# A change to a kernel

A Trainium2 kernel in raw Bass. Each change is traced through the code before it is run; then its result is given, and at the end why.

## The inputs

From the reference program:

~~~python
kernel_name = 'mk_seq_preln_d1_jaxref_r8_34bab7'
~~~

The reference program's inputs, by name, type and shape:

~~~text
L0_attn_x: float32 [2, 2048, 128]
L0_attn_in_W: float32 [128, 128]
L0_attn_in_b: float32 [128]
L0_attn_log_dt: float32 [128]
L0_attn_C: float32 [128, 32, 2]
L0_attn_log_A_real: float32 [128, 32]
L0_attn_A_imag: float32 [128, 32]
L0_attn_D_skip: float32 [128]
L0_attn_glu_W: float32 [256, 128]
L0_attn_glu_b: float32 [256]
L0_attn_out_W: float32 [128, 128]
L0_attn_out_b: float32 [128]
L0_ffn_router_w: float32 [128, 14]
L0_ffn_rms_w: float32 [14, 128]
L0_ffn_w1: float32 [14, 128, 256]
L0_ffn_w2: float32 [14, 256, 128]
L0_ffn_rms_w_s: float32 [2, 128]
L0_ffn_w1_s: float32 [2, 128, 256]
L0_ffn_w2_s: float32 [2, 256, 128]
~~~

## The kernel

This version passes the check below. Parts that the changes do not touch are left out, as marked.

~~~python
from contextlib import ExitStack
import numpy as np
import concourse.bass as bass
from concourse import mybir
F32 = mybir.dt.float32
U32 = mybir.dt.uint32
ALU = mybir.AluOpType
ACT = mybir.ActivationFunctionType
AX = mybir.AxisListType
P = 128
LN_EPS = 1e-5
RMS_EPS = 1.1920929e-07
# ... lines 13 to 19 left out
def build_kernel(nc, x, in_w, in_b, log_dt, c_par, log_a, a_imag, d_skip, glu_w, glu_b,
                 out_w, out_b, router_w, rms_w, w1, w2, rms_ws, w1s, w2s, out):
    B, L, D = x.shape
    N = a_imag.shape[1]
    NT = B * L // P
    NC = L // P
    NPAIR = D // 2
    NG, HG = 4, D // 4
    PG = HG // 2
# ... lines 29 to 41 left out
    ROW = D + 2
    NOWHERE = 1 << 20
    CH = NT // 4
# ... lines 45 to 48 left out
    HALF = NC // 2
    assert SH_FIRST + SH_LOOP * LOOPS == NT
    assert (NBLK - STEP) % UNROLL == 0 and (B, L, D, N) == (2, 2048, 128, 32) and (E, ES, HID) == (14, 2, 256)
    ctx = ExitStack()
    with ctx:
        def sb(name, shape, dt=F32):
            return ctx.enter_context(nc.sbuf_tensor(name, shape, dt))
        def sem(name):
            return ctx.enter_context(nc.semaphore(name))
        bank = [ctx.enter_context(nc.psum_tensor(f"bank{i}", [P, 512], F32)) for i in range(8)]
        x_sb = sb("x_sb", [P, NT, D])
        xn = sb("xn", [P, NT, D])
        xnT = sb("xnT", [P, 2, 512])
        u = sb("u", [P, D, NT])
        v1 = sb("v1", [P, D, 2, N])
# ... lines 64 to 71 stand in the diff
        rnd = area[:, 12288:13312]
# ... lines 73 to 81 stand in the diff
        y_sb = xn
        w1_sb = v1_flat[:, 4096:8192].rearrange("p (e m) -> p e m", e=EA)
        w2_sb = v1_flat[:, 0:4096].rearrange("p (e c d) -> p e c d", e=EA, c=HC)
        h0T = v2_flat[:, 0:4096]
        yT = v2_flat[:, 4096:5120].rearrange("p (z m) -> p z m", z=2)
        aT = v2_flat[:, 5120:6144].rearrange("p (z m) -> p z m", z=2)
        sg = v2_flat[:, 6144:7168].rearrange("p (z m) -> p z m", z=2)
        ga = v2_flat[:, 7168:8192].rearrange("p (z m) -> p z m", z=2)
        hx = area[:, 0:NT * 2 * ROW].rearrange("p (i k c) -> p i k c", i=NT, k=2)
# ... lines 91 to 97 left out
        which = u_flat[:, 960:960 + 8 * TILES].bitcast(U32).rearrange("p (i n) -> p i n", i=TILES)
        esum, bsum = [u_flat[0:1, 1024 + 128 * i:1024 + 128 * i + LOADS] for i in range(2)]
        xs = area[:, NT * 2 * ROW:NT * 2 * ROW + UNROLL * ROW].rearrange("p (z c) -> p z c", z=UNROLL)
        xsT = area[:, 9880:10264].rearrange("p (z c) -> p z c", z=3)
        act_sb = area[:, 10264:11032].rearrange("p (z c) -> p z c", z=3)
        yb = area[:, 11032:11032 + STEP * D].rearrange("p (z c) -> p z c", z=STEP)
        ysh = area[:, 11800:12824].rearrange("p (z e m) -> p z e m", z=2, e=ES * HC)
        wc = v2_flat[:, 5120:8192].rearrange("p (z w c) -> p z w c", z=STEP, w=2)
        yl = area[:, 0:8192].rearrange("p (i m) -> p i m", i=NT)
        ident = sb("ident", [P, P])
# ... lines 108 to 118 stand in the diff
        z33 = sb("z33", [P, N + 1])
        r33 = sb("r33", [P, N + 1])
# ... lines 121 to 134 left out
        den = sb("den", [P, N])
        t = [sb(f"t{i}", [P, N]) for i in range(8)]
# ... lines 137 to 147 stand in the diff
        roots = sb("roots", [P, CH, 2, 4])
        shift = sb("shift", [P, CH, 4])
        glubh = sb("glubh", [P, 1])
        rs0 = sb("rs0", [P, NT])
        rs1 = sb("rs1", [P, NT])
        rstd = sb("rstd", [P, NT])
        nmr = sb("nmr", [P, NT])
        rs2 = sb("rs2", [P, NT])
        rs1p = sb("rs1p", [P, NT])
# ... lines 157 to 171 left out
        pos = sb("pos", [P, 2, NT], U32)
        etab = sb("etab", [P, NBLK + STEP], U32)
        btab = sb("btab", [P, LOADS], U32)
        ptab = sb("ptab", [P, E], U32)
# ... lines 176 to 182 stand in the diff
        b_in = sem("b_in")
        const_ready = sem("const_ready")
        pool_step = sem("pool_step")
        dve_step = sem("dve_step")
        act_step = sem("act_step")
        ab_ready = sem("ab_ready")
        ab_out = sem("ab_out")
        abb_in = [sem(f"abb_in{g}") for g in range(NG)]
        abb_used = sem("abb_used")
        turns_ready = sem("turns_ready")
        psin_ready = sem("psin_ready")
# ... lines 194 to 202 stand in the diff
        xnT_ready = sem("xnT_ready")
        u_ps = sem("u_ps")
        u_ready = sem("u_ready")
        r0_ready = sem("r0_ready")
        mag_ready = sem("mag_ready")
# ... lines 208 to 217 stand in the diff
        lw_act = sem("lw_act")
        cbig_ready = sem("cbig_ready")
        cbig_zero = sem("cbig_zero")
        k_ps = sem("k_ps")
        k_ready = sem("k_ready")
        kp_out = [sem(f"kp_out{g}") for g in range(NG)]
# ... lines 224 to 232 stand in the diff
        y_ps = sem("y_ps")
        yq_ready = sem("yq_ready")
# ... lines 235 to 241 left out
        rms_ready = sem("rms_ready")
# ... lines 243 to 285 left out
        def table_product(engine, g, r):
            return engine.tensor_tensor(v1[:, g * HG:(g + 1) * HG, r], mag[:, g].rearrange("p (h n) -> p h n", h=HG),
                                        trig[g][:, r].rearrange("p (h n) -> p h n", h=HG), ALU.mult)
        def weigh_states(engine, link, b, lo, hi):
            c = slice(NC * b + lo, NC * b + hi)
            shape = [P, 2, NX, hi - lo]
            engine.tensor_tensor(mul1[:, :, :, c], lw[:, 1:3, :].unsqueeze(3).broadcast_to(shape), st[:, :, :, c], ALU.mult)
            link(engine.tensor_tensor(mul2[:, :, :, c], lw[:, 5, :].unsqueeze(1).unsqueeze(3).broadcast_to(shape),
                                      st[:, ::-1, :, c], ALU.mult))
            return engine.tensor_tensor(mul1[:, :, :, c], mul1[:, :, :, c], mul2[:, :, :, c], ALU.add)
        def state_copy(k, r, b, lo, hi):
            m, e = k // 2, k % 2
            return (s_bd[64 * e + 32 * r:64 * e + 32 * r + 32, m::2, e, NC * b + lo + 1:NC * b + hi + 1],
                    mul1[32 * k:32 * k + 32, r, :, NC * b + lo:NC * b + hi])
# ... lines 300 to 303 left out
        def _(sp):
# ... lines 305 to 308 left out
            def load_x(g):
                sp.dma_start(x_sb[:, 8 * g:8 * g + 8, :], x_tok[:, 8 * g:8 * g + 8, :]).then_inc(x_in[g], 16)
# ... lines 311 to 313 left out
            sp.dma_start(ab_dram.ap(), ab[:].rearrange("p a n -> p (a n)")).then_inc(ab_out, 16)
            sp.wait_ge(ab_out, 16)
# ... lines 316 to 337 stand in the diff
            sp.dma_start(w1_sb[:, 0:E], w1.rearrange("e p m -> p e m")).then_inc(ew_in, 16)
            sp.dma_start(w1_sb[:, E:EA], w1s.rearrange("e p m -> p e m")).then_inc(ew_in, 16)
# ... lines 340 to 345 left out
            for e in range(E):
                r = sp.value_load(ptab[0:1, e:e + 1], min_val=0, max_val=(NULL - 1) * P)
                sp.dma_start(xs_dram.ap()[bass.ds(r, P), :], xinit[:]).then_inc(pads_out, 16)
            sp.wait_ge(pads_out, 16 * (E + 1))
            xs_rows = xs_dram.ap().rearrange("(b p) c -> p b c", p=P)
            def load_rows(n, z0, routed=None):
                _, places = nc.values_load_multi_w_load_instructions(
                    btab[0:1, bass.ds(n, 4)], engines=[mybir.EngineType.SP], min_val=0, max_val=NULL)
                if routed is not None:
                    sp.wait_ge(rows_out, routed)
                for z, r in enumerate(places, z0):
                    sp.dma_start(xs[:, z, :], xs_rows[:, bass.ds(r, 1), :]
                                 .rearrange("p b c -> p (b c)")).then_inc(xs_in[z], 16)
            for z in range(0, UNROLL, 4):
                load_rows(z, z, 16 * 2 * NT if z == 0 else None)
# ... lines 361 to 370 left out
            for c in range(CH):
                rows = slice(4 * c, 4 * c + 4)
                sp.wait_ge(sum_ready, c + 1)
                sp.dma_start(out_tok[:, rows], x_sb[:, rows]).then_inc(out_done, 16)
# ... lines 375 to 378 left out
        def _(pool):
            g_ = nc.gpsimd
            steps = [0]
            def link(ins):
                steps[0] += 1
                ins.then_inc(pool_step, 1)
                pool.wait_ge(pool_step, steps[0])
            link(g_.memset(ident[:], 0.0))
            link(g_.affine_select(out=ident[:], in_=ident[:], compare_op=ALU.not_equal, fill=1.0,
                                  base=0, pattern=[[-1, P]], channel_multiplier=1))
            link(g_.memset(exch[:], 0.0))
            link(g_.affine_select(out=exch[:], in_=exch[:], compare_op=ALU.not_equal, fill=1.0,
                                  base=-(P - 1), pattern=[[1, P]], channel_multiplier=1))
# ... lines 392 to 406 stand in the diff
            link(ts(em[:], ey[:], 1.0 / FACT[9], None, ALU.mult))
            for k in (8, 7, 6, 5, 4, 3, 2, 1):
# ... lines 409 to 424 left out
            tt(er[:], er[:], tS[:], ALU.subtract)
# ... lines 426 to 429 left out
            link(tt(gr[:], gr[:], tmp[:], ALU.subtract))
# ... lines 431 to 440 left out
            link(tt(cb[:], cb[:], tmp[:], ALU.subtract))
            ts(q2[:, 0, :], er[:], 2.0, None, ALU.mult)
            link(ts(q2[:, 1, :], cb[:], -2.0, None, ALU.mult))
            tt(er[:], q2[:, 0, :], lr[:], ALU.mult)
            tt(tS[:], q2[:, 1, :], li[:], ALU.mult)
            tt(cb[:], q2[:, 0, :], li[:], ALU.mult)
            link(tt(tmp[:], q2[:, 1, :], lr[:], ALU.mult))
            tt(q1[:, 2, :], er[:], tS[:], ALU.add)
            tt(q1[:, 3, :], cb[:], tmp[:], ALU.subtract)
# ... lines 450 to 457 stand in the diff
            g_.iota(iota_e[:], pattern=[[1, E]], base=0, channel_multiplier=0, allow_small_or_imprecise_dtypes=True)
            g_.iota(region[:], pattern=[[RB * P, E]], base=0, channel_multiplier=0,
# ... lines 460 to 469 stand in the diff
                g_.tensor_tensor(x_sb[:, rows], x_sb[:, rows], outb_bc[:].unsqueeze(1).broadcast_to([P, 8, D]),
                                 ALU.add).then_inc(r0_ready, 1)
            pool.wait_ge(yq_ps, 8)
            ids = hx[:, :, :, D:D + 1].bitcast(U32).rearrange("p i k o -> p i (k o)")
            g_.iota(ids, pattern=[[2, NT], [1, 2]], base=0, channel_multiplier=2 * NT).then_inc(ids_ready, 1)
            pool.wait_ge(t0_ps, NG)
            g_.iota(seen[:, :, 0], pattern=[[RB, E]], base=0, channel_multiplier=0, allow_small_or_imprecise_dtypes=True)
            link(g_.memset(first, 1.0))
            g_.memset(first[:, :, 0:1], 0.0).then_inc(iota_ready, 1)
            pool.wait_ge(ids_ready, 1)
            for c in range(CH):
                pool.wait_ge(hx_ready, c + 1)
                pool.wait_ge(pos_ready, c + 1)
                for i in range(TILES * c, TILES * c + TILES):
                    for k in range(2):
                        pool.indirect_dma_start(out=xs_dram.ap(), out_offset=bass.IndirectOffsetOnAxis(ap=pos[:, k, i:i + 1], axis=0),
# ... lines 486 to 488 left out
            def send_block(z):
                pool.indirect_dma_start(out=y_dram.ap(), out_offset=bass.IndirectOffsetOnAxis(ap=ybi[:, z:z + 1].bitcast(U32), axis=0),
# ... lines 491 to 495 left out
            with pool.Fori(0, LOOPS) as it:
                for z in range(UNROLL):
                    pool.wait_ge(yb_ready, it * UNROLL + (STEP + z + 1 + 2))
                    g_.sem_inc(pool_turn, 1)
                    send_block(z % STEP)
        @block.vector
        def _(dve):
            v = nc.vector
            steps = [0]
            def link(ins):
# ... lines 506 to 511 stand in the diff
            link(v.tensor_scalar(q33[:], z33[:], -(MAGIC + 127.0), None, ALU.add))
            link(v.scalar_tensor_tensor(out=r33[:], in0=q33[:], scalar=-LN2_HI, in1=p33[:], op0=ALU.mult, op1=ALU.add))
# ... lines 514 to 522 left out
            v.engine_nop().then_inc(ab_ready, 1)
# ... lines 524 to 527 left out
            link(v.tensor_tensor(fr[:], fr[:], frq[:], ALU.subtract))
# ... lines 529 to 533 left out
            def ln_stats(g):
                dve.wait_ge(x_in[g], 16)
# ... lines 536 to 547 stand in the diff
                link(v.scalar_tensor_tensor(out=y0, in0=y1, scalar=1.68191391, in1=y0, op0=ALU.add, op1=ALU.mult))
                link(v.tensor_tensor(y1, ve[:], y0, ALU.mult))
                link(v.tensor_tensor(y1, y1, y0, ALU.mult))
                link(v.tensor_scalar(y2, y1, 0.375, -1.25, ALU.mult, ALU.add))
                link(v.tensor_tensor(y2, y2, y1, ALU.mult))
                link(v.scalar_tensor_tensor(out=rstd[:], in0=y2, scalar=1.875, in1=y0, op0=ALU.add, op1=ALU.mult))
# ... lines 554 to 564 stand in the diff
                    dve.wait_ge(mag_ready, g - 1)
                f = abb[g][:, :, N:2 * N]
                rv = rnd.rearrange("p (h n) -> p h n", h=HG)
                arg = trig[g][:, 1].rearrange("p (h n) -> p h n", h=HG)
                link(v.tensor_scalar(rv, f, srow[:, 0:1], MAGIC, ALU.mult, ALU.add))
                link(v.tensor_scalar(rnd, rnd, -MAGIC, None, ALU.add))
                ins = v.scalar_tensor_tensor(out=arg, in0=f, scalar=srow[:, 0:1], in1=rv,
                                             op0=ALU.mult, op1=ALU.subtract)
                link(ins)
                v.tensor_scalar(trig[g][:, 0].bitcast(U32), trig[g][:, 1].bitcast(U32), 0x7FFFFFFF, None,
                                ALU.bitwise_and).then_inc(arg_ready, 1)
# ... lines 576 to 648 stand in the diff
            li_b = lw[:, 3:5, :].unsqueeze(3).broadcast_to([P, 2, NX, B])
            for j in range(1, NC - 1):
# ... lines 651 to 656 left out
                if j == HALF - 1:
                    for b in range(B):
                        weigh_states(v, link, b, 0, HALF).then_inc(mul_ready, 1)
# ... lines 660 to 666 stand in the diff
                        dst, src = state_copy(k, r, b, HALF, NC - 1)
                        last = v.tensor_copy(dst, src)
# ... lines 669 to 679 left out
            def over_experts(a):
                return a.unsqueeze(2).broadcast_to([P, TILES, E])
            after, nb, cnb, wgt = [x_[:] for x_ in e14]
# ... lines 683 to 686 left out
            def need(step):
                dve.wait_ge(dve_step, step)
            def chunk_step(c, r):
                norm, routes = c < CH, 0 <= r < CH
                if norm:
                    k = slice(TILES * c, TILES * c + TILES)
                    src, y0, tmp, root = vars2[:, c], root0[:, c], roott[:, c], roots[:, c]
# ... lines 694 to 710 left out
                if norm:
# ... lines 712 to 715 left out
                    v.engine_nop().then_inc(x2_ready, 1)
                if routes:
# ... lines 718 to 720 left out
                    v.tensor_tensor(lgm, lg, over_experts(best[:, :, 0]), ALU.subtract).then_inc(lg_ready, 1)
# ... lines 722 to 794 left out
                if routes:
                    need(a)
                    v.tensor_tensor(hx[:, kr, 1, D + 1], hx[:, kr, 0, D + 1], e2[:], ALU.mult).then_inc(pos_ready, 1)
# ... lines 798 to 807 left out
            def add_shared(u_, from_bank):
                dve.wait_ge(so_ps, u_ + 1)
                row = x_sb[:, bass.ds(u_, 1), :].rearrange("p i d -> p (i d)")
                v.tensor_tensor(row, bank[from_bank][:, 0:D], row, ALU.add).then_inc(so_added, 1)
# ... lines 812 to 830 left out
            v.engine_nop().then_inc(btab_ready, 1)
            dve.wait_ge(o_ps, CH)
            v.engine_nop().then_inc(yb_ready, 2)
            def fetch_weights(at, z):
                r = dve.value_load(etab[0:1, bass.ds(at, 1)], min_val=0, max_val=(E - 1) * HID)
                v.tensor_copy(wc[:, z % STEP], v1_flat.rearrange("p (w m) -> p w m", w=2)[:, :, bass.ds(r, HID)]).then_inc(wc_ready, 1)
# ... lines 837 to 842 left out
            def finish_block(n, z):
# ... lines 844 to 846 left out
                v.tensor_copy(ybi[:, z:z + 1].bitcast(U32), xs[:, row, D:D + 1].bitcast(U32))
                v.tensor_scalar(yb[:, z], bank[4 + z % 2][:, 0:D], xs[:, row, D + 1:D + 2], None,
# ... lines 849 to 858 left out
            for c in range(CH):
                rows = slice(4 * c, 4 * c + 4)
                dve.wait_ge(y_in[c], 16)
                link(v.tensor_tensor(x_sb[:, rows], x_sb[:, rows], yl[:, rows, 0:D], ALU.add))
                v.tensor_tensor(x_sb[:, rows], x_sb[:, rows], yl[:, rows, D:2 * D], ALU.add).then_inc(sum_ready, 1)
        @block.scalar
        def _(act):
            a = nc.scalar
            steps = [0]
            def link(ins):
                steps[0] += 1
                ins.then_inc(act_step, 1)
                act.wait_ge(act_step, steps[0])
            act.dma_start(wnat[:, 0, :], in_w).then_inc(w_in, 16)
            act.dma_start(wnat[:, 1:3, :], glu_w.rearrange("(c p) h -> p c h", p=P)).then_inc(w_in, 16)
            act.dma_start(wnat[:, 3, :], out_w).then_inc(w_in, 16)
            act.dma_start(inb_bc[:], in_b.partition_broadcast(P)).then_inc(b_in, 16)
            act.dma_start(outb_bc[:], out_b.partition_broadcast(P)).then_inc(b_in, 16)
            act.dma_start(glub[:], glu_b.rearrange("(c p) -> p c", p=P), allow_slow_non_contiguous=True).then_inc(b_in, 16)
# ... lines 878 to 884 stand in the diff
                    act.wait_ge(u_ps, i - 1)
                a.copy(xnT[:, i % 2, :], bank[i % 2][:]).then_inc(xnT_ready, 1)
            act.wait_ge(const_ready, 1)
            act.wait_ge(ab_ready, 1)
            a.activation(mag128[:], ab[:, 0, :], ACT.Exp, scale=float(P))
            act.wait_ge(wT_ps, 1)
            a.copy(wT[:, 0:3].rearrange("p c m -> p (c m)"), bank[4][:, 0:3 * P])
            a.activation(wT[:, 3], bank[4][:, 3 * P:4 * P], ACT.Copy, scale=0.5).then_inc(wT_ready, 1)
            a.copy(rmsT[:], bank[5][:, 0:EA]).then_inc(rms_ready, 1)
            def magnitude(g):
                act.wait_ge(abb_in[g], 16)
                a.activation(mag[:, g].rearrange("p (h n) -> p h n", h=HG), abb[g][:, :, 0:N], ACT.Exp,
                             scale=srow[:, 0:1]).then_inc(mag_ready, 1)
            def sines(g):
                act.wait_ge(arg_ready, g + 1)
# ... lines 900 to 975 stand in the diff
                    for r in range(2):
                        dst, src = state_copy(k, r, b, HALF, NC - 1)
                        last = a.copy(dst, src)
            last.then_inc(sbd_act, 1)
            act.wait_ge(t0_ps, NG)
            def gelu(i):
                act.wait_ge(y_ps, i + 1)
                a.activation(yq[:, 512 * i:512 * i + 512], bank[i][:], ACT.Gelu).then_inc(yq_ready, 1)
            gelu(0)
            for i in range(0, 8, 2):
# ... lines 986 to 989 left out
                a.copy(y_tiles(i), bank[i][:].rearrange("p (x k c) -> p c x k", x=4, k=4)).then_inc(y_ready, 1)
            def copy_yT(c):
# ... lines 992 to 994 left out
                a.copy(yT[:, c % 2], bank[0][:]).then_inc(yT_ready, 1)
            def gate_glu(c):
# ... lines 997 to 999 left out
                a.activation(ga[:, c % 2], bank[2][:], ACT.Identity, bias=glub[:, 0:1]).then_inc(ga_ready, 1)
                a.activation(sg[:, c % 2], bank[3][:], ACT.Tanh, bias=glubh[:], scale=0.5).then_inc(sg_ready, 1)
            def normalise(c):
                act.wait_ge(scale_ready, c + 1)
                k = slice(4 * c, 4 * c + 4)
                for i in range(4):
                    last = a.activation(hx[:, 4 * c + i, 0, 0:D], x_sb[:, 4 * c + i, :], ACT.Identity,
                                        bias=shift[:, c, i:i + 1], scale=roots[:, c, 0, i:i + 1])
                last.then_inc(h0_ready, 1)
                act.wait_ge(h0_ready, c + 1)
                a.copy(hx[:, k, 1, 0:D], hx[:, k, 0, 0:D]).then_inc(hx_ready, 1)
            def copy_h0T(c):
                act.wait_ge(hT_ps, c + 1)
                a.copy(h0T[:, 512 * c:512 * c + 512], bank[5][:]).then_inc(hT_ready, 1)
# ... lines 1014 to 1048 left out
            def copy_xsT(n, z):
                act.wait_ge(xt_ps, n + 1)
                act.wait_ge(hid_ps, n + 1)
                a.copy(xsT[:, z % 3], bank[z % 2][:, 0:P]).then_inc(xt_ready, 1)
# ... lines 1053 to 1076 left out
                act.dma_start(yl[:, rows], y_tok[:, rows]).then_inc(y_in[c], 16)
        @block.tensor
        def _(pe):
# ... lines 1080 to 1122 stand in the diff
                    last.then_inc(v2_ps, 1)
# ... lines 1124 to 1175 stand in the diff
                last.then_inc(t0_ps, 1)
            pe.wait_ge(sbd_act, 1)
            pe.wait_ge(sbd_dve, 1)
            def read_states(i):
                for p in range(8 * i, 8 * i + 8):
                    m, x_ = p % 2, p // 2
                    last = mm(bank[i][64 * m:64 * m + 64, P * (x_ % 4):P * (x_ % 4) + P],
                              s_bd[:, p].rearrange("p e c -> p (e c)"), v2[:, p, :],
                              start=False, stop=(x_ % 4 == 3), skip_group_check=True)
                last.then_inc(y_ps, 1)
            def turn_gelu(i):
                pe.wait_ge(yq_ready, i + 1)
                for q in range(4):
                    last = tr(bank[i][:, P * q:P * q + P], yq[:, 512 * i + P * q:512 * i + P * q + P], ident[:])
# ... lines 1190 to 1197 left out
            def turn_y(c):
                if c:
                    pe.wait_ge(yT_ready, c)
                for q in range(4):
                    last = tr(bank[0][:, P * q:P * q + P], y_sb[:, 4 * c + q, :], ident[:])
                last.then_inc(yT_ps, 1)
            def glu_products(c):
# ... lines 1205 to 1209 left out
                mm(bank[3][:], wT[:, 2, :], yT[:, c % 2], start=True, stop=True).then_inc(ag_ps, 1)
# ... lines 1211 to 1232 left out
            def count_routes(c):
# ... lines 1234 to 1238 left out
                mm(here, ones[:], upto[:, :, 0:TILES].rearrange("p e i -> p i e"), start=False, stop=True).then_inc(rank_ps, 1)
# ... lines 1240 to 1256 left out
            mm(bank[1][:, 0:E], ones[:], upto[:, :, TILES], start=True, stop=True).then_inc(count_ps, 1)
# ... lines 1258 to 1282 left out
            def turn_rows(n, loads, z):
                pe.wait_ge(xs_in[z % UNROLL], loads)
                pe.wait_ge(xt_ready, n + 1)
                tr(bank[z % 2][:, 0:P], xs[:, z % UNROLL, 0:D], ident[:]).then_inc(xt_ps, 1)
# ... lines 1287 to 1337 left out
~~~

## The check

Each version is built for the chip and then run in the instruction-level simulator with its race detector on. The run must end, and the outputs must be finite and agree with the reference within bounds. A version can fail by a data race, a semaphore race, a deadlock, NaN or inf, wrong values, a read of memory that it has not written, or a refusal by the build. The simulator fills memory that was never written with NaN and refuses most reads of bytes that still belong to an earlier tile.

## Change 1, to the kernel above

~~~diff
--- before.py
+++ after.py
@@ -64,8 +64,9 @@
         v2 = sb("v2", [P, NPAIR, P])
         area = sb("area", [P, 13312])
         v2_flat = v2[:].rearrange("p q s -> p (q s)")
+        xn_flat = xn[:].rearrange("p i d -> p (i d)")
         abb = [a_.rearrange("p (h c) -> p h c", h=HG) for a_ in
-               (area[:, 0:2048], area[:, 2048:4096], v2_flat[:, 3584:5632], v2_flat[:, 5632:7680])]
+               (area[:, 0:2048], area[:, 2048:4096], xn_flat[:, 0:2048], xn_flat[:, 2048:4096])]
         mag = area[:, 4096:8192].rearrange("p (g m) -> p g m", g=NG)
         trig = [t_.rearrange("p (r m) -> p r m", r=2) for t_ in
                 (area[:, 8192:10240], area[:, 10240:12288], area[:, 0:2048], area[:, 2048:4096])]
@@ -73,9 +74,8 @@
         s_bd = area[:, 8192:12288].rearrange("p (q e c) -> p q e c", q=NPAIR, e=2)
         st = sb("st", [P, 2, NX, NT])
         v1_flat = v1[:].rearrange("p h r n -> p (h r n)")
-        xn_flat = xn[:].rearrange("p i d -> p (i d)")
         hank = [h_.rearrange("p (h t) -> p h t", h=HG)
-                for h_ in (area[:, 0:4096], area[:, 4096:8192], xn_flat, v1_flat[:, 4096:8192])]
+                for h_ in (xn_flat, area[:, 0:4096], area[:, 4096:8192], v1_flat[:, 4096:8192])]
         yq = area[:, 0:4096]
         mul1 = v1_flat[:, 0:2048].rearrange("p (r x t) -> p r x t", r=2, x=NX)
         mul2 = v1_flat[:, 2048:4096].rearrange("p (r x t) -> p r x t", r=2, x=NX)
@@ -108,11 +108,11 @@
         exch = sb("exch", [P, P])
         srow = sb("srow", [P, 1])
         halfpi = sb("halfpi", [P, 1])
-        mhalf = sb("mhalf", [P, NT])
+        zero = sb("zero", [P, 1])
         inb_bc = sb("inb_bc", [P, D])
         outb_bc = sb("outb_bc", [P, D])
         glub = sb("glub", [P, 2])
-        dskip = sb("dskip", [HG, NG])
+        dskip = sb("dskip", [P, NG])
         wnat = v2[:, NPAIR - 4:NPAIR, :]
         wT = sb("wT", [P, 4, P])
         p33 = sb("p33", [P, N + 1])
@@ -137,11 +137,13 @@
         q1 = sb("q1", [P, 4, N])
         q2 = sb("q2", [P, 2, N])
         lw = sb("lw", [P, 6, NX])
-        cbig = sb("cbig", [P, NG, 512])
-        ksb = sb("ksb", [HG, NG, 256])
+        cbig = sb("cbig", [P, NPAIR, 32])
+        ksb = sb("ksb", [P, NG, 256])
         stats = sb("stats", [P, NT, 6])
         mv = sb("mv", [P, NT, 2])
         ve = sb("ve", [P, NT])
+        wsum = sb("wsum", [P, 1])
+        rstdr = sb("rstdr", [P, NT])
         vars2 = sb("vars2", [P, CH, 2, 4])
         root0 = sb("root0", [P, CH, 2, 4])
         roott = sb("roott", [P, CH, 2, 4])
@@ -176,7 +178,7 @@
         xs_dram = nc.dram_tensor("xs_dram", [NROW, ROW], F32, kind="Internal")
         y_dram = nc.dram_tensor("y_dram", [ROUTES, D], F32, kind="Internal")
         ab_dram = nc.dram_tensor("ab_dram", [D, 2 * N], F32, kind="Internal")
-        kp_dram = nc.dram_tensor("kp_dram", [D, 256], F32, kind="Internal")
+        kp_dram = nc.dram_tensor("kp_dram", [NG * P, 256], F32, kind="Internal")
         par_in = sem("par_in")
         x_in = [sem(f"x_in{g}") for g in range(4)]
         w_in = sem("w_in")
@@ -194,9 +196,13 @@
         inv_ready = sem("inv_ready")
         btab_ready = sem("btab_ready")
         pads_out = sem("pads_out")
-        xn_ready = sem("xn_ready")
         scaled = sem("scaled")
-        xn_act = sem("xn_act")
+        rev_ps = sem("rev_ps")
+        centred = sem("centred")
+        dskip_zero = sem("dskip_zero")
+        dskip_in = sem("dskip_in")
+        st_act = sem("st_act")
+        st_dve = sem("st_dve")
         wT_ps = sem("wT_ps")
         wT_ready = sem("wT_ready")
         xnT_ps = sem("xnT_ps")
@@ -208,10 +214,8 @@
         arg_ready = sem("arg_ready")
         trig_ready = sem("trig_ready")
         v1_dve = sem("v1_dve")
-        v1_pool = sem("v1_pool")
         v2_ps = sem("v2_ps")
         v2_act = sem("v2_act")
-        v2_dve = sem("v2_dve")
         x0_ready = sem("x0_ready")
         q_ready = sem("q_ready")
         q_ps = sem("q_ps")
@@ -224,9 +228,6 @@
         hank_in = [sem(f"hank_in{g}") for g in range(NG)]
         t0_ps = sem("t0_ps")
         b_ps = sem("b_ps")
-        b_act = sem("b_act")
-        b_dve = sem("b_dve")
-        sbd_zero = sem("sbd_zero")
         mul_ready = sem("mul_ready")
         sbd_act = sem("sbd_act")
         sbd_dve = sem("sbd_dve")
@@ -316,22 +317,23 @@
             for g in range(NG):
                 src = bass.AP(ab_dram, g * HG * 2 * N, [[0, P], [1, HG * 2 * N]])
                 sp.dma_start(abb[g].rearrange("p h c -> p (h c)"), src).then_inc(abb_in[g], 16)
+            sp.wait_ge(dskip_zero, 1)
+            for b in range(4):
+                sp.dma_start(dskip[32 * b:32 * b + 8, :], d_skip.rearrange("(g b r) -> b r g", g=NG, b=4)[b],
+                             allow_slow_non_contiguous=True).then_inc(dskip_in, 16)
             for g in range(NG):
-                sp.wait_ge(k_ready, g + 1)
-                sp.dma_start(kp_dram.ap()[g * HG:(g + 1) * HG, :], ksb[:, g, :]).then_inc(kp_out[g], 16)
-                sp.wait_ge(kp_out[g], 16)
-                if g < 2:
+                if g == 0:
                     sp.wait_ge(mag_ready, NG)
                     sp.wait_ge(abb_used, NG)
-                    sp.wait_ge(v1_dve, NG)
-                    sp.wait_ge(v1_pool, NG)
-                if g == 2:
-                    sp.wait_ge(xnT_ps, 8)
-                if g == 3:
-                    sp.wait_ge(b_ps, 8)
+                elif g < 3:
+                    sp.wait_ge(v1_dve, 2 * NG)
+                else:
+                    sp.wait_ge(b_ps, NG)
                     sp.wait_ge(v2_ps, 16)
-                src = bass.AP(kp_dram, g * HG * 256, [[1, P], [256, HG], [1, P]])
-                sp.dma_start(hank[g], src).then_inc(hank_in[g], 16)
+                sp.wait_ge(kp_out[g], 16)
+                for b in range(4):
+                    src = bass.AP(kp_dram, (g * P + 32 * b) * 256, [[1, P], [256, 8], [1, P]])
+                    sp.dma_start(hank[g][:, 8 * b:8 * b + 8, :], src).then_inc(hank_in[g], 16)
             sp.wait_ge(xinit_ready, 1)
             sp.dma_start(xs_dram.ap()[NULL * P:NROW, :], xinit[:]).then_inc(pads_out, 16)
             sp.wait_ge(t0_ps, NG)
@@ -392,15 +394,12 @@
             link(g_.iota(srow[:], pattern=[[0, 1]], base=0, channel_multiplier=1,
                          allow_small_or_imprecise_dtypes=True))
             g_.memset(halfpi[:], PI / 2)
-            link(g_.memset(mhalf[:], -0.5))
+            link(g_.memset(zero[:], 0.0))
+            g_.memset(dskip[:], 0.0).then_inc(dskip_zero, 1)
             link(g_.memset(xinit[:], 0.0))
             g_.memset(xinit[:, D:D + 1].bitcast(U32), NOWHERE).then_inc(xinit_ready, 1)
             g_.memset(cbig[:], 0.0).then_inc(cbig_zero, 1)
             g_.memset(ksb[:], 0.0).then_inc(const_ready, 1)
-            def imaginary_half(g):
-                pool.wait_ge(mag_ready, g + 1)
-                pool.wait_ge(trig_ready, g + 1)
-                table_product(g_, g, 1).then_inc(v1_pool, 1)
             tt, ts = g_.tensor_tensor, g_.tensor_scalar
             pool.wait_ge(ab_ready, 1)
             link(ts(ey[:], ab[:, 0, :], -24.0, 1.0 / 32, ALU.max, ALU.mult))
@@ -450,8 +449,6 @@
             tt(q1[:, 0, :], mag128[:], cs128[:], ALU.mult)
             link(tt(q1[:, 1, :], mag128[:], sn[:, 1, :], ALU.mult))
             g_.engine_nop().then_inc(q_ready, 1)
-            for g in range(NG):
-                imaginary_half(g)
             link(g_.memset(ones[:], 1.0))
             link(g_.affine_select(out=upper[:], in_=ones[:], compare_op=ALU.is_gt, fill=0.0,
                                   base=0, pattern=[[1, P]], channel_multiplier=-1))
@@ -460,10 +457,8 @@
                     allow_small_or_imprecise_dtypes=True)
             g_.iota(blk[:], pattern=[[1, LOADS]], base=0, channel_multiplier=0,
                     allow_small_or_imprecise_dtypes=True).then_inc(iota_ready, 1)
-            pool.wait_ge(v1_dve, NG)
-            pool.wait_ge(v1_pool, NG)
-            g_.memset(area[:, 8192:12288], 0.0).then_inc(sbd_zero, 1)
-            pool.wait_ge(mul_ready, 2 * B)
+            pool.wait_ge(y_ps, 1)
+            pool.wait_ge(b_in, 48)
             pool.wait_ge(x0_ready, 1)
             for g in range(4):
                 rows = slice(8 * g, 8 * g + 8)
@@ -506,6 +501,10 @@
                 steps[0] += 1
                 ins.then_inc(dve_step, 1)
                 dve.wait_ge(dve_step, steps[0])
+            dve.wait_ge(w_in, 48)
+            link(v.tensor_reduce(out=wsum[:], in_=wnat[:, 0, :], axis=AX.X, op=ALU.add))
+            link(v.tensor_scalar(wsum[:], wsum[:], 1.0 / D, None, ALU.mult))
+            v.tensor_scalar(wnat[:, 0, :], wnat[:, 0, :], wsum[:, 0:1], None, ALU.subtract).then_inc(centred, 1)
             dve.wait_ge(par_in, 64)
             link(v.tensor_scalar(p33[:], p33[:], -87.0, 88.0, ALU.max, ALU.min))
             link(v.tensor_scalar(z33[:], p33[:], LOG2E, MAGIC + 127.0, ALU.mult, ALU.add))
@@ -536,12 +535,15 @@
                 for i in range(8 * g, 8 * g + 8):
                     last = v.bn_stats(stats[:, i, :], x_sb[:, i, :])
                 link(last)
-                for i in range(8 * g, 8 * g + 8):
-                    last = v.bn_aggr(mv[:, i, :], stats[:, i, :])
-                link(last)
             def ln_scale():
                 y0, y1, y2 = rs0[:], rs1[:], rs2[:]
-                link(v.tensor_scalar(ve[:], mv[:, :, 1], LN_EPS, None, ALU.add))
+                v.tensor_tensor(y0, stats[:, :, 1], stats[:, :, 4], ALU.add)
+                v.tensor_tensor(y1, stats[:, :, 1], stats[:, :, 4], ALU.subtract)
+                link(v.tensor_tensor(y2, stats[:, :, 2], stats[:, :, 5], ALU.add))
+                v.tensor_scalar(mv[:, :, 0], y0, 0.5, None, ALU.mult)
+                link(v.scalar_tensor_tensor(out=y1, in0=y1, scalar=0.25, in1=y1, op0=ALU.mult, op1=ALU.mult))
+                link(v.scalar_tensor_tensor(out=y1, in0=y2, scalar=1.0 / D, in1=y1, op0=ALU.mult, op1=ALU.add))
+                link(v.tensor_scalar(ve[:], y1, LN_EPS, None, ALU.add))
                 link(v.tensor_scalar(y0.bitcast(U32), ve[:].bitcast(U32), -0.5, RSQRT_SEED, ALU.mult, ALU.add))
                 link(v.scalar_tensor_tensor(out=y1, in0=ve[:], scalar=-0.703952253, in1=y0, op0=ALU.mult, op1=ALU.mult))
                 link(v.tensor_tensor(y1, y1, y0, ALU.mult))
@@ -554,11 +556,9 @@
                 v.tensor_scalar(rs1p[:], rstd[:], 1.0, None, ALU.add)
                 v.scalar_tensor_tensor(out=nmr[:], in0=mv[:, :, 0], scalar=-1.0, in1=rstd[:],
                                        op0=ALU.mult, op1=ALU.mult).then_inc(scaled, 1)
-            def ln_norm(g):
-                for i in range(8 * g, 8 * g + 8):
-                    last = v.tensor_scalar(xn[:, i, :], x_sb[:, i, :], mv[:, i, 0:1], rstd[:, i:i + 1],
-                                           ALU.subtract, ALU.mult)
-                last.then_inc(xn_ready, 1)
+            def reversed_roots():
+                dve.wait_ge(rev_ps, 1)
+                link(v.tensor_copy(rstdr[:], bank[0][:, 0:NT]))
             def table_args(g):
                 dve.wait_ge(abb_in[g], 16)
                 if g >= 2:
@@ -576,73 +576,47 @@
                 v.engine_nop().then_inc(abb_used, 1)
             def evict_u(i):
                 dve.wait_ge(u_ps, i + 1)
-                src = bank[2 + i % 2][:].rearrange("p (c h) -> p h c", c=4)
-                v.tensor_tensor(u[:, :, 4 * i:4 * i + 4], src, inb_bc[:].unsqueeze(2).broadcast_to([P, D, 4]),
-                                ALU.add).then_inc(u_ready, 1)
-            def real_half(g):
+                for c in range(4):
+                    last = v.scalar_tensor_tensor(out=u[:, :, 4 * i + c], in0=bank[2 + i % 6][:, P * c:P * c + P],
+                                                  scalar=rstdr[:, 4 * i + c:4 * i + c + 1], in1=inb_bc[:],
+                                                  op0=ALU.mult, op1=ALU.add)
+                last.then_inc(u_ready, 1)
+            def products(g):
                 dve.wait_ge(mag_ready, g + 1)
                 dve.wait_ge(trig_ready, g + 1)
                 table_product(v, g, 0).then_inc(v1_dve, 1)
-            def evict_k(g):
-                dve.wait_ge(k_ps, g + 1)
-                link(v.tensor_copy(ksb[:, g, 127:255], bank[7][HG * g:HG * g + HG, 0:P]))
-                v.tensor_tensor(ksb[:, g, 127:128], ksb[:, g, 127:128], dskip[:, g:g + 1], ALU.add).then_inc(k_ready, 1)
+                table_product(v, g, 1).then_inc(v1_dve, 1)
             dve.wait_ge(const_ready, 1)
-            def evict_v2_odd(g):
-                for i in range(4 * g + 1, 4 * g + 4, 2):
-                    dve.wait_ge(v2_ps, i + 1)
-                    v.tensor_copy(v2[:, 4 * i:4 * i + 4, :], bank[4 + i % 3][:]
-                                  .rearrange("p (q s) -> p q s", q=4)).then_inc(v2_dve, 1)
             for g in range(4):
                 ln_stats(g)
             ln_scale()
             table_args(0)
-            ln_norm(0)
+            reversed_roots()
             table_args(1)
-            ln_norm(1)
-            table_args(2)
-            table_args(3)
-            real_half(0)
-            dve.wait_ge(b_in, 64)
-            evict_u(0)
-            evict_u(1)
-            real_half(1)
-            evict_u(2)
-            evict_u(3)
-            real_half(2)
+            dve.wait_ge(b_in, 48)
+            for i in range(8):
+                evict_u(i)
+            products(0)
             dve.wait_ge(q_ps, 1)
             dve.wait_ge(cbig_zero, 1)
             for e in range(2):
-                dst = cbig[64 * e:64 * e + 64].rearrange("p g m -> p (g m)")
-                for g in range(NG):
-                    lo = 512 * g + e
-                    last = v.tensor_copy(dst[:, lo:lo + 34 * 15 + 1:34], bank[7][0:64, HG * g + e:HG * (g + 1):2])
+                dst = cbig[64 * e:64 * e + 64].rearrange("p (b i) m -> p b (i m)", i=4)
+                last = v.tensor_copy(dst[:, :, e:e + 34 * 3 + 1:34],
+                                     bank[7][0:64, e:P:2].rearrange("p (b i) -> p b i", i=4))
             last.then_inc(cbig_ready, 1)
-            evict_u(4)
-            evict_u(5)
-            real_half(3)
-            evict_u(6)
-            evict_u(7)
-            dve.wait_ge(abb_used, NG)
-            evict_v2_odd(0)
+            table_args(2)
+            products(1)
             dve.wait_ge(lw_act, 1)
             v.tensor_scalar(lw[:, 2, :], lw[:, 1, :], -1.0, None, ALU.mult)
             v.tensor_scalar(lw[:, 3, :], lw[:, 4, :], -1.0, None, ALU.mult)
             link(v.tensor_scalar(lw[:, 5, :], lw[:, 5, :], -1.0, None, ALU.mult))
-            evict_v2_odd(1)
-            evict_k(0)
-            evict_k(1)
-            for i in range(8):
-                dve.wait_ge(b_ps, i + 1)
-                for m in range(2):
-                    k = 2 * m + 1
-                    for r in range(2):
-                        src = bank[i][64 + 32 * r:96 + 32 * r].rearrange(
-                            "p (j m e c) -> p j m e c", j=4, m=2, e=2)[:, :, m, 1, :]
-                        last = v.tensor_copy(st[32 * k:32 * k + 32, r, 4 * i:4 * i + 4, :], src)
-                last.then_inc(b_dve, 1)
-            link(v.engine_nop())
-            dve.wait_ge(b_act, 8)
+            table_args(3)
+            products(2)
+            products(3)
+            dve.wait_ge(b_ps, NG)
+            link(v.tensor_copy(st[:, :, 24:32, :], bank[3][:].rearrange("p (r x c) -> p r x c", r=2, x=8)))
+            v.engine_nop().then_inc(st_dve, 1)
+            dve.wait_ge(st_act, NG - 1)
             sv = st[:].rearrange("p r x (b j) -> p r x b j", b=B)
             m1, m2 = [rnd[:, 128 * i:128 * i + 128].rearrange("p (r x b) -> p r x b", r=2, x=NX) for i in range(2)]
             lr_b = lw[:, 0, :].unsqueeze(1).unsqueeze(3).broadcast_to([P, 2, NX, B])
@@ -660,7 +634,6 @@
             for b in range(B):
                 link(weigh_states(v, link, b, HALF, NC - 1))
                 v.engine_nop().then_inc(mul_ready, 1)
-            dve.wait_ge(sbd_zero, 1)
             for b in range(B):
                 for k in (1, 3):
                     for r in range(2):
@@ -878,7 +851,6 @@
             act.dma_start(rmsn[0:E, :], rms_w).then_inc(rms_in, 16)
             act.dma_start(rmsn[E:EA, :], rms_ws).then_inc(rms_in, 16)
             act.dma_start(rw[:], router_w).then_inc(rms_in, 16)
-            act.dma_start(dskip[:], d_skip.rearrange("(g p) -> p g", p=HG), allow_slow_non_contiguous=True).then_inc(b_in, 16)
             def evict_xnT(i):
                 act.wait_ge(xnT_ps, i + 1)
                 if i >= 2:
@@ -900,76 +872,68 @@
                 a.activation(trig[g][:, 1], trig[g][:, 1], ACT.Sin, scale=TWO_PI)
                 a.activation(trig[g][:, 0], trig[g][:, 0], ACT.Sin, scale=-TWO_PI,
                              bias=halfpi[:]).then_inc(trig_ready, 1)
+            for i in range(2):
+                evict_xnT(i)
             act.wait_ge(turns_ready, 1)
             a.activation(sn[:], fr[:], ACT.Sin, scale=TWO_PI)
             a.activation(cs128[:], frq[:, 1, :], ACT.Sin, scale=-TWO_PI, bias=halfpi[:])
             a.activation(sh[:], fr[:, 0, :], ACT.Sin, scale=TWO_PI / 2).then_inc(psin_ready, 1)
+            for i in range(2, 8):
+                evict_xnT(i)
             for g in range(NG):
                 magnitude(g)
-            def evict_v2(g, step=1):
-                for i in range(4 * g, 4 * g + 4, step):
+            def evict_v2(g):
+                for i in range(4 * g, 4 * g + 4):
                     act.wait_ge(v2_ps, i + 1)
                     a.copy(v2[:, 4 * i:4 * i + 4, :], bank[4 + i % 3][:]
                            .rearrange("p (q s) -> p q s", q=4)).then_inc(v2_act, 1)
-            def normalise_x(g):
-                act.wait_ge(scaled, 1)
-                for i in range(8 * g, 8 * g + 8):
-                    last = a.activation(xn[:, i, :], x_sb[:, i, :], ACT.Identity, bias=nmr[:, i:i + 1],
-                                        scale=rstd[:, i:i + 1])
-                last.then_inc(xn_act, 1)
             def evict_k(g):
                 act.wait_ge(k_ps, g + 1)
-                link(a.copy(ksb[:, g, 127:255], bank[7][HG * g:HG * g + HG, 0:P]))
-                a.activation(ksb[:, g, 127:128], bank[7][HG * g:HG * g + HG, 0:1], ACT.Identity,
+                link(a.copy(ksb[:, g, 127:255], bank[7][:, 0:P]))
+                a.activation(ksb[:, g, 127:128], bank[7][:, 0:1], ACT.Identity,
                              bias=dskip[:, g:g + 1]).then_inc(k_ready, 1)
-            normalise_x(2)
+                act.wait_ge(k_ready, g + 1)
+                act.dma_start(kp_dram.ap()[g * P:(g + 1) * P, :], ksb[:, g, :]).then_inc(kp_out[g], 16)
+            def evict_states(g):
+                act.wait_ge(b_ps, g + 1)
+                a.copy(st[:, :, 8 * g:8 * g + 8, :],
+                       bank[g][:].rearrange("p (r x c) -> p r x c", r=2, x=8)).then_inc(st_act, 1)
             sines(0)
-            evict_xnT(0)
-            evict_xnT(1)
             sines(1)
-            normalise_x(3)
-            evict_xnT(2)
-            evict_xnT(3)
+            act.wait_ge(q_ps, 1)
+            turned = bank[6][:, 0:P].rearrange("p (y q x) -> p y q x", y=2, q=2)
+            a.copy(lw[:, 0:2, :], turned[:, :, 0])
+            a.copy(lw[:, 4:6, :], turned[:, :, 1]).then_inc(lw_act, 1)
+            evict_states(0)
+            evict_v2(0)
             sines(2)
-            evict_xnT(4)
-            evict_xnT(5)
-            act.wait_ge(q_ps, 1)
-            for k in range(4):
-                for q, to in enumerate((0, 4, 1, 5)):
-                    last = a.copy(lw[32 * k:32 * k + 32, to, :], bank[6][32 * q:32 * q + 32, k:P:4])
-            last.then_inc(lw_act, 1)
+            act.wait_ge(dskip_in, 64)
+            evict_k(0)
+            evict_states(1)
+            evict_v2(1)
             sines(3)
-            evict_xnT(6)
-            evict_xnT(7)
-            act.wait_ge(abb_used, NG)
-            evict_v2(0, 2)
-            evict_v2(1, 2)
-            for i in range(8):
-                act.wait_ge(b_ps, i + 1)
-                for m in range(2):
-                    k = 2 * m
-                    for r in range(2):
-                        src = bank[i][32 * r:32 + 32 * r].rearrange(
-                            "p (j m e c) -> p j m e c", j=4, m=2, e=2)[:, :, m, 0, :]
-                        last = a.copy(st[32 * k:32 * k + 32, r, 4 * i:4 * i + 4, :], src)
-                last.then_inc(b_act, 1)
+            evict_k(1)
+            evict_states(2)
             evict_v2(2)
-            act.wait_ge(b_in, 64)
             evict_k(2)
             evict_v2(3)
             evict_k(3)
-            act.wait_ge(xn_ready, 2)
-            act.wait_ge(xn_act, 2)
-            for i in range(NT):
-                last = a.activation(x_sb[:, i, :], x_sb[:, i, :], ACT.Identity, bias=nmr[:, i:i + 1], scale=rs1p[:, i:i + 1])
-            last.then_inc(x0_ready, 1)
-            act.wait_ge(sbd_zero, 1)
+            act.wait_ge(v1_dve, 4)
+            link(a.copy(area[:, 8192:12288], zero[:].broadcast_to([P, 4096])))
+            def add_norm(lo, hi):
+                for i in range(lo, hi):
+                    last = a.activation(x_sb[:, i, :], x_sb[:, i, :], ACT.Identity, bias=nmr[:, i:i + 1],
+                                        scale=rs1p[:, i:i + 1])
+                return last
+            act.wait_ge(scaled, 1)
+            add_norm(0, NT // 2)
             for b in range(B):
                 act.wait_ge(mul_ready, b + 1)
                 for k in range(4):
                     for r in range(2):
                         dst, src = state_copy(k, r, b, 0, HALF)
                         a.copy(dst, src)
+            add_norm(NT // 2, NT).then_inc(x0_ready, 1)
             for b in range(B):
                 act.wait_ge(mul_ready, B + b + 1)
                 for k in (0, 2):
@@ -1080,43 +1044,46 @@
             mm, tr = nc.tensor.matmul, nc.tensor.transpose
             pe.wait_ge(const_ready, 1)
             pe.wait_ge(w_in, 48)
+            pe.wait_ge(centred, 1)
             for c in range(4):
                 last = tr(bank[4][:, P * c:P * c + P], wnat[:, c, :], ident[:])
             pe.wait_ge(rms_in, 48)
             tr(bank[5][:, 0:EA], rmsn[:], ident[0:EA, 0:EA]).then_inc(wT_ps, 1)
-            def turn_xn(i):
+            def turn_x(i):
                 if i % 2 == 0:
-                    pe.wait_ge(*((xn_ready, i // 2 + 1) if i < 4 else (xn_act, i // 2 - 1)))
+                    pe.wait_ge(x_in[i // 2], 16)
                 if i >= 2:
                     pe.wait_ge(xnT_ready, i - 1)
                 for c in range(4):
-                    last = mm(bank[i % 2][:, P * c:P * c + P], xn[:, 4 * i + c, :], exch[:], start=True, stop=True)
+                    last = mm(bank[i % 2][:, P * c:P * c + P], x_sb[:, 4 * i + c, :], exch[:], start=True, stop=True)
                 last.then_inc(xnT_ps, 1)
             def project_in(i):
                 pe.wait_ge(xnT_ready, i + 1)
                 if i == 0:
                     pe.wait_ge(wT_ready, 1)
-                if i >= 2:
-                    pe.wait_ge(u_ready, i - 1)
+                    pe.wait_ge(rms_ready, 1)
+                if i >= 6:
+                    pe.wait_ge(u_ready, i - 5)
                 for c in range(4):
-                    last = mm(bank[2 + i % 2][:, P * c:P * c + P], xnT[:, i % 2, P * c:P * c + P], wT[:, 0, :],
+                    last = mm(bank[2 + i % 6][:, P * c:P * c + P], xnT[:, i % 2, P * c:P * c + P], wT[:, 0, :],
                               start=True, stop=True)
                 last.then_inc(u_ps, 1)
+            def states(g):
+                pe.wait_ge(v1_dve, 2 * g + 2)
+                pe.wait_ge(u_ready, 8)
+                for x_ in range(8):
+                    for r in range(2):
+                        for k in range(4):
+                            h = HG * g + 4 * x_ + k
+                            last = mm(bank[g][32 * k:32 * k + 32, 256 * r + 32 * x_:256 * r + 32 * x_ + 32],
+                                      v1[:, h, r, :], u[:, h, :], start=True, stop=True)
+                last.then_inc(b_ps, 1)
             def turn_tables(g):
-                pe.wait_ge(v1_dve, g + 1)
-                pe.wait_ge(v1_pool, g + 1)
                 for i in range(4 * g, 4 * g + 4):
-                    if i >= 11:
-                        pe.wait_ge(v2_act, i - 6)
-                    elif i >= 3:
-                        pe.wait_ge(*((v2_act, (i - 3) // 2 + 1) if i % 2 else (v2_dve, (i - 2) // 2)))
-                    else:
-                        pe.wait_ge(rms_ready, 1)
+                    if i >= 3:
+                        pe.wait_ge(v2_act, i - 2)
                     if i == 2:
                         pe.wait_ge(lw_act, 1)
-                    if i == 8:
-                        pe.wait_ge(b_act, 8)
-                        pe.wait_ge(b_dve, 8)
                     for q in range(4):
                         p = 4 * i + q
                         last = tr(bank[4 + i % 3][:, P * q:P * q + P], v1[:, 2 * p:2 * p + 2].rearrange("p h r n -> p (h r n)"), ident[:])
@@ -1124,52 +1091,42 @@
             def impulse(g):
                 if g == 0:
                     pe.wait_ge(cbig_ready, 1)
-                if g < 2:
-                    pe.wait_ge(v2_act, 2 * g + 2)
-                    pe.wait_ge(v2_dve, 2 * g + 2)
                 else:
-                    pe.wait_ge(v2_act, 4 * g)
-                for j in range(PG):
-                    last = mm(bank[7][HG * g:HG * g + HG, 0:P], cbig[:, g, 32 * j:32 * j + 32], v2[:, PG * g + j, :],
-                              start=(j == 0), stop=(j == PG - 1))
+                    pe.wait_ge(k_ready, g)
+                pe.wait_ge(v2_act, 4 * g + 4)
+                for i in range(4):
+                    for b in range(4):
+                        p = PG * g + 4 * b + i
+                        last = mm(bank[7][32 * b:32 * b + 32, 0:P], cbig[:, p, :], v2[:, p, :],
+                                  start=(i == 0), stop=(i == 3), skip_group_check=True)
                 last.then_inc(k_ps, 1)
-            turn_xn(0)
+            turn_x(0)
             for i in range(8):
                 if i < 7:
-                    turn_xn(i + 1)
+                    turn_x(i + 1)
+                if i == 6:
+                    pe.wait_ge(xnT_ready, 7)
+                    pe.wait_ge(scaled, 1)
+                    mm(bank[0][:, 0:NT], exch[:], rstd[:], start=True, stop=True).then_inc(rev_ps, 1)
                 project_in(i)
-                if i == 5:
-                    pe.wait_ge(q_ready, 1)
-                    tr(bank[6][:, 0:P], q1[:].rearrange("p q n -> p (q n)"), ident[:])
-                    tr(bank[7][0:64, 0:P], q2[:].rearrange("p q n -> p (q n)"), ident[:]).then_inc(q_ps, 1)
-            turn_tables(0)
-            impulse(0)
-            turn_tables(1)
-            impulse(1)
             pe.wait_ge(u_ready, 8)
-            pe.wait_ge(v1_dve, NG)
-            pe.wait_ge(v1_pool, NG)
-            pe.wait_ge(v2_act, 4)
-            pe.wait_ge(v2_dve, 4)
-            pe.wait_ge(k_ready, 2)
-            for i in range(8):
-                for q in range(8):
-                    p = 8 * i + q
-                    last = mm(bank[i][:, 64 * q:64 * q + 64], v1[:, 2 * p:2 * p + 2].rearrange("p h r n -> p (h r n)"),
-                              u[:, 2 * p:2 * p + 2, :].rearrange("p h c -> p (h c)"), start=True, stop=True)
-                last.then_inc(b_ps, 1)
-            turn_tables(2)
-            impulse(2)
-            turn_tables(3)
-            impulse(3)
+            pe.wait_ge(q_ready, 1)
+            for c in range(4):
+                for k in range(4):
+                    mm(bank[6][32 * k:32 * k + 32, 32 * c:32 * c + 32], q1[:, c, :], ident[:, k:P:4], start=True, stop=True)
+            tr(bank[7][0:64, 0:P], q2[:].rearrange("p q n -> p (q n)"), ident[:]).then_inc(q_ps, 1)
+            for g in range(NG):
+                states(g)
+                turn_tables(g)
+                impulse(g)
             pe.wait_ge(k_ready, NG)
+            pe.wait_ge(v2_act, 16)
+            pe.wait_ge(st_act, NG - 1)
+            pe.wait_ge(st_dve, 1)
             for g in range(NG):
-                pe.wait_ge(hank_in[g], 16)
+                pe.wait_ge(hank_in[g], 64)
                 for q in range(HG):
                     h = HG * g + q
-                    if h % 16 == 0:
-                        pe.wait_ge(b_act, h // 16 + 1)
-                        pe.wait_ge(b_dve, h // 16 + 1)
                     k, x_ = h % 4, h // 4
                     last = mm(bank[x_ // 4][32 * k:32 * k + 32, P * (x_ % 4):P * (x_ % 4) + P], u[:, h, :], hank[g][:, q, :],
                               start=(x_ % 4 == 0), stop=False, skip_group_check=True)
~~~

### Trace

1. The diff, hunk by hunk.
 - Views: `abb[2:4]` move to `xn_flat`; `hank` becomes (xn_flat, area 0:4096, area 4096:8192, v1 upper half).
 - Constants: `mhalf` becomes `zero`; `dskip`, `ksb` and `cbig` are reshaped; `wsum` and `rstdr` are new.
 - `kp_dram` grows to 512 rows. Semaphores: `xn_ready, xn_act, v1_pool, v2_dve, b_act, b_dve, sbd_zero` go; `rev_ps, centred, dskip_zero, dskip_in, st_act, st_dve` come.
 - SP: four dskip DMAs, new gates before the `hank` loads.
 - Pool: loses the imaginary products and the `s_bd` memset; waits on `y_ps` and `b_in` 48.
 - DVE: centres `wnat[:,0]`, takes statistics without `bn_aggr`, scales in `evict_u`, makes both products, evicts only bank 3 of the states, loses `dve.wait_ge(sbd_zero, 1)`.
 - ACT: evicts xnT, v2, k and three state banks, zeroes `area[:, 8192:12288]`, runs `add_norm` in two halves.
 - PE: `turn_x` on raw x, `states` with 32-wide outputs, new impulse, new gates before the `hank` products.

2. Are the moved views free when written? `hank[0]` fills `xn_flat`, which holds abb 2 and 3. SP waits `mag_ready` 4 and `abb_used` 4, the two readers of all four abb. `hank[1]` and `hank[2]` lie over trig 2/3 and mag; `sp.wait_ge(v1_dve, 2 * NG)` is 8, and `products(3)` makes the eighth increment. `hank[3]` lies over v1 heads 64 to 127: `b_ps` 4 and `v2_ps` 16 cover both PE readers. Closed by those waits.

3. LayerNorm fold. x·(W − mean W) is scaled by rstd in `evict_u`. Time is reversed by `exch`, so rstd must be too: `mm(bank[0][:, 0:NT], exch[:], rstd[:])` gives that. Bank 0 is free because PE waits `xnT_ready` 7, the seventh eviction (i=6, bank 0). `rstdr` is copied under `link` before the first `evict_u`. Variance is (M2 even + M2 odd)/128 plus a quarter of the squared mean difference, which is right for two equal halves. The in-place `y1` operations are separated by links.

4. Projection banks: `2 + i % 6` gives 2,3,4,5,6,7,2,3. Banks 4 and 5 held the weight turns, and `wT_ready` and `rms_ready` are awaited at i=0. At i=6 `u_ready` 1 frees bank 2, at i=7 `u_ready` 2 frees bank 3. Is there a cycle? `rev_ps` is issued before `project_in(6)`, so DVE can reach `evict_u(0)`, and `scaled` needs only x. No cycle.

5. `cbig`: column e + 34·i inside 128 is row i, column 2i+e, for p = 4b'+i, so head 2p+e goes to row 32b + 2i+e of bank 7. The dskip DMA puts index 32g+8b+r at partition 32b+r, which agrees. Its memset comes first by `dskip_zero`; 4 DMAs make 64, and ACT waits `dskip_in` 64. Only one impulse accumulation is open per quadrant, started at i=0. The Hankel source offset (gP+32b)·256 with 8 rows reads at most column 254 of a 256-column row. These agree.

6. `lw`: bank 6 block c holds q1[4j+k, c, n] at partition 32k+n, column j. `turned[:, :, 0]` is c=0,2 into lw 0,1, and c=1,3 into lw 4,5, the old mapping (0,4,1,5). PE holds off bank 6 at i=2 by `lw_act`.

7. Loop order for g=0: `products(0)` gives `v1_dve` 2, PE `states(0)` gives `b_ps` 1, ACT `evict_states(0)`, then `evict_v2(0)` against `v2_act, i - 2`. For g=2, `table_args(2)` gives `arg_ready` 3 before `sines(2)`, and writes trig 2 over abb 0 after `mag_ready` 1. For g=3, `impulse(3)` waits `k_ready` 3, which `evict_k(2)` makes. `kp_out` is incremented by ACT's own DMA after `act.wait_ge(k_ready, g + 1)`. No hang appears.

8. `mul1` and `mul2` lie over v1 heads 0 to 63, which `turn_tables(0)` and `(1)` read. DVE waits `b_ps` 4, made by `states(3)`, after those transposes on PE; the Trainium skill says matmuls complete in program order. Closed.

9. `s_bd`, area 8192:12288. Zeroing now is ACT's `link(a.copy(area[:, 8192:12288], zero[:].broadcast_to([P, 4096])))`, behind `v1_dve` 4, so trig 0 and 1 are dead. `zero` is written before `const_ready`, which ACT waited on. ACT's own copies follow the link. But who else writes `s_bd`? DVE does: for k in (1,3), `dst, src = state_copy(k, r, b, HALF, NC - 1)` and `v.tensor_copy(dst, src)`, at partitions 64 to 127 (e=1). The zeroing covers all 128 partitions.

10. Does any DVE wait follow ACT's zeroing? The removed line stood just before this loop. Remaining DVE waits there: `b_ps` 4, `st_act` NG−1 = 3, and its own `dve_step`. `st_act` 3 is made by `evict_states(2)`, after which ACT still has `evict_v2(2)`, `evict_k(2)`, `evict_v2(3)`, `evict_k(3)` and only then the zeroing. `mul_ready` runs from DVE to ACT, the wrong direction. The link on `act_step` is waited on by ACT alone. PE's `sbd_act` and `sbd_dve` order both against the reads, not against each other. So DVE's state copies and ACT's zero fill overlap in bytes with no order.

11. Could six left-out lines of the recurrence carry such a wait? They are unchanged, and no printed semaphore is incremented after the zero copy except `act_step`, `x0_ready` (after `add_norm(NT // 2, NT)`, which itself awaits DVE's `mul_ready`) and `sbd_act`. `x0_ready` would order it, but the printed waiter is Pool, and the removed explicit wait shows that DVE relied on `sbd_zero` here.

12. If the fill is late it would also erase carried states in the 64..127 half, giving wrong values; ACT has v2 and k evictions plus 4096 elements ahead, so lateness is possible. The unordered pair itself is there on every schedule.

13. Remaining: `x_sb` is rewritten by `add_norm` after `scaled`, and ACT has by then evicted xnT 7, so PE's reads are done. Pool's bias add waits `x0_ready`. Both hold.

14. Weighing: the algebra, banks and hank gates hold. The one fault found is the write–write pair on `s_bd` between ACT's zero copy and DVE's `state_copy`, left without a wait when `sbd_zero` went. A data race report is to be expected, ahead of any wrong value.

Verdict before the run: it fails with a data race (chance of passing: 12 in 100).

### Result

The version failed with a data race.

~~~text
RaceCondition: Single-core race (core 0)
WRITE(area) without proper synchronization with prior op WRITE(area) which is Activation instruction #70, but this WRITE is only synchronized with Activation instructions through #59.
Prior Instruction I-2932 : ACT TensorCopy wait:S[v1_dve]>=4 out=[dt.float32@area_set+8192:[[13312, 128], [1, 4096]]] in=[dt.float32@zero_set:[[1, 128], [0, 4096]]]  update:S[act_step]++1
Current Instruction I-1529 : DVE TensorCopy out=[dt.float32@area_set+860201:[[13312, 32], [128, 32], [1, 7]]] in=[dt.float32@v1_set+262152:[[8192, 32], [32, 32], [1, 7]]] 
Prior Instruction Traceback:
  File
~~~

## Trying a fix

Steps 9 and 10 found this fault: Activation instruction #70, I-2932, is the zero fill behind `v1_dve` 4, and DVE's I-1529 is a `state_copy` synchronized with Activation only through #59. The repair must signal the fill's completion to DVE before those copies.

~~~diff
--- before.py
+++ after.py
@@ -229,4 +229,5 @@
         t0_ps = sem("t0_ps")
         b_ps = sem("b_ps")
+        sbd_zero = sem("sbd_zero")
         mul_ready = sem("mul_ready")
         sbd_act = sem("sbd_act")
@@ -635,4 +636,5 @@
                 link(weigh_states(v, link, b, HALF, NC - 1))
                 v.engine_nop().then_inc(mul_ready, 1)
+            dve.wait_ge(sbd_zero, 1)
             for b in range(B):
                 for k in (1, 3):
@@ -920,5 +922,6 @@
             evict_k(3)
             act.wait_ge(v1_dve, 4)
-            link(a.copy(area[:, 8192:12288], zero[:].broadcast_to([P, 4096])))
+            a.copy(area[:, 8192:12288], zero[:].broadcast_to([P, 4096])).then_inc(sbd_zero, 1)
+            act.wait_ge(sbd_zero, 1)
             def add_norm(lo, hi):
                 for i in range(lo, hi):
~~~

The fill now increments `sbd_zero`, which both ACT and DVE await before they copy states. ACT reaches the fill without needing any `mul_ready`, and DVE has posted all of its `mul_ready` increments before it waits, so no cycle arises. The semaphore total returns to that of the passing kernel. What remains is a second fault in the later phases, which this race stopped the run from reaching; the printed overlaps there look ordered. Chance of passing: 88 in 100.

The patched version passed the check.

The run confirms that the patch cures the race in the simulator; it was not run on a chip. No more order is added than the bytes need: ACT waits for its own fill as the `link` already made it do, and the fill stays on ACT. DVE's second-half copies may no longer overlap the fill. The fill could likely also be issued earlier on ACT, after `v1_dve` 4; no run tested that.

## Why change 1 failed

The rule comes from the message: two engines' writes to the same bytes of `area` need an order between them. Before the change, Pool's memset incremented `sbd_zero` and DVE waited on it ahead of its copies; that pair of lines protected them.

A chip is exposed too: the Trainium skill's page "Trainium Architecture — The Big Picture" says engines are independent and unsynced access to one memory is a real hazard. A late fill would erase states (not run).

The trace in hindsight. The verdict before the run was right, by the true cause. Steps 9 and 10 decided it.

Step 4, "`scaled` needs only x", is false: on DVE it also follows `dve.wait_ge(w_in, 48)`, `dve.wait_ge(par_in, 64)` and `dve.wait_ge(const_ready, 1)`; there is still no cycle.

Step 11, "no printed semaphore is incremented after the zero copy except `act_step`, `x0_ready`" and `sbd_act`, is false: `yq_ready`, `y_ready`, `hx_ready` and others follow, though all after `t0_ps` and `sbd_act`. That step rested partly on the left-out recurrence lines; the message settles that no wait there covers the fill.

The patched version's pass supports the fold, bank and gate checks in the simulator.

To carry over. When a buffer's clearing moves to another engine and its semaphore is removed, list every engine that later reads or writes the buffer and find for each an order after the new clear, by a direct wait or through other engines; a link that only the clearing engine awaits does not by itself order any other engine.
